# A change to a kernel

A Trainium2 kernel in raw Bass. Each change is traced through the code before it is run; then its result is given, and at the end why.

## The inputs

From the reference program:

~~~python
kernel_name = 'mk_seq_postln_d1_jaxref_r8_3904c6'
_drawn_inputs = setup_inputs
def setup_inputs(seed: int=0):
    np.random.seed(seed)
    _w = jnp.asarray
    def _L0_attn_setup():
        import jax, jax.numpy as jnp
        import numpy as np
        D_MODEL, N_HEADS, BATCH, SEQ = (128, 16, 2, 256)
        def get_freqs(seq, n_dim):
            inv_freq = 1.0 / 10000.0 ** (jnp.arange(0, n_dim, 2, dtype=jnp.float32) / n_dim)
            pos = jnp.arange(seq, dtype=jnp.float32)
            return pos[:, None] * inv_freq[None, :]
        def rope(x, freq):
            cos = jnp.cos(freq)[None, :, None, :]
            sin = jnp.sin(freq)[None, :, None, :]
            x1, x2 = (x[..., ::2], x[..., 1::2])
            r1 = x1 * cos - x2 * sin
            r2 = x1 * sin + x2 * cos
            return jnp.stack([r1, r2], axis=-1).reshape(x.shape)
        key = jax.random.key(seed)
        ks = jax.random.split(key, 5)
        w_scale = 0.01
        return {'x': jax.random.normal(ks[0], (BATCH, SEQ, D_MODEL), dtype=jnp.float32), 'qw': jax.random.normal(ks[1], (D_MODEL, D_MODEL), dtype=jnp.float32) * w_scale, 'kw': jax.random.normal(ks[2], (D_MODEL, D_MODEL), dtype=jnp.float32) * w_scale, 'vw': jax.random.normal(ks[3], (D_MODEL, D_MODEL), dtype=jnp.float32) * w_scale, 'ow': jax.random.normal(ks[4], (D_MODEL, D_MODEL), dtype=jnp.float32) * w_scale}
    _L0_attn_in = _L0_attn_setup()
    def _L0_ffn_setup():
        import jax, jax.numpy as jnp
        import numpy as np
        B, S, D, F, E, K = (4, 256, 128, 512, 4, 2)
        key = jax.random.key(seed)
        k = jax.random.split(key, 6)
        x = jax.random.normal(k[0], (B, S, D), jnp.float32)
        router_w = jax.random.normal(k[1], (D, E), jnp.float32) * D ** (-0.5)
        router_b = jnp.zeros((E,), jnp.float32)
        w1 = jax.random.normal(k[2], (E, D, F), jnp.float32) * 0.02
        w3 = jax.random.normal(k[3], (E, D, F), jnp.float32) * 0.02
        w2 = jax.random.normal(k[4], (E, F, D), jnp.float32) * 0.02
        return {'x': x, 'router_w': router_w, 'router_b': router_b, 'w1': w1, 'w3': w3, 'w2': w2}
    _L0_ffn_in = _L0_ffn_setup()
    _d = {'L0_attn_x': _L0_attn_in['x'], 'L0_attn_qw': _L0_attn_in['qw'], 'L0_attn_kw': _L0_attn_in['kw'], 'L0_attn_vw': _L0_attn_in['vw'], 'L0_attn_ow': _L0_attn_in['ow'], 'L0_ffn_router_w': _L0_ffn_in['router_w'], 'L0_ffn_router_b': _L0_ffn_in['router_b'], 'L0_ffn_w1': _L0_ffn_in['w1'], 'L0_ffn_w3': _L0_ffn_in['w3'], 'L0_ffn_w2': _L0_ffn_in['w2']}
    _x0 = _d['L0_attn_x']
    _d['L0_attn_x'] = jax.random.normal(jax.random.fold_in(jax.random.key(seed), 1), (2, 1024, 128), dtype=_x0.dtype)
    del _x0
    return _d
def setup_inputs(seed=0):
    import zlib
    import numpy as np
    out = dict(_drawn_inputs(seed))
    spreads = {'L0_ffn_router_b': (0.0, 0.8)}
    factors = {'L0_attn_qw': 8.0,
     'L0_attn_kw': 8.0,
     'L0_attn_vw': 8.0,
     'L0_attn_ow': 8.0,
     'L0_ffn_router_w': 8.0,
     'L0_ffn_w1': 6.408,
     'L0_ffn_w3': 6.392,
     'L0_ffn_w2': 6.372}
    for name, (base, spread) in spreads.items():
        noise = np.random.default_rng([zlib.crc32(name.encode()), seed]).standard_normal(out[name].shape)
        drawn = base * np.exp(spread * noise) if base else spread * noise
        out[name] = jnp.asarray(drawn.astype(out[name].dtype))
    for name, factor in factors.items():
        out[name] = (out[name] * factor).astype(out[name].dtype)
    return out
~~~

## The kernel

This version passes the check below. Parts that the changes do not touch are left out, as marked.

~~~python
from contextlib import ExitStack
import numpy as np
import concourse.bass as bass
from concourse import mybir
F32 = mybir.dt.float32
F32R = mybir.dt.float32r
BF16 = mybir.dt.bfloat16
ALU = mybir.AluOpType
ACT = mybir.ActivationFunctionType
AX = mybir.AxisListType
P = 128
B, S, D = 2, 1024, 128
H = 16
DH = D // H
E, F = 4, 512
T = B * S
EPS = 1e-5
GH = 4
QD = P // GH
NG = H // GH
GROUPS = B * NG
CH = 512
NC = S // CH
CHUNKS = T // CH
TI = CH // P
NB = CH // QD
KT = S // P
QROWS = 3 * DH + 2
KROWS = 3 * DH
MASKED = -1e30
FT = F // P
UNITS = E * FT
S_UNITS = [(0, j, 0) for j in range(CH // QD)]
S_UNITS += [(1, j, half) for j in range(CH // QD, S // QD) for half in range(2)]
T_UNITS = [(c, kt, h) for c in range(NC) for kt in range(TI * (c + 1)) for h in range(GH)]
NS = len(S_UNITS)
NT = len(T_UNITS)
SEG_S = [sum(u[0] == c for u in S_UNITS) for c in range(NC)]
SEG_T = [sum(u[0] == c for u in T_UNITS) for c in range(NC)]
NPV = NT // GH
SB = 3
TB = 3
HB = 4
PB = 3
C_STEPS = 15
C_FROM, C_EVERY = 4, 3
PROJ_FIRST = 6
PROJ_AT = (6, 14, 20)
V_AT = (10, 17, 19)
S_LATE, S_EARLY = 0, 3
MROWS_AT, NORM_AT, MROWS0_AT, NORM0_AT = 5, 12, 19, 25
def stage_plan(with_s, with_t):
    s_units = S_UNITS if with_s else []
    t_units = [(u, 0) for u in T_UNITS[GH:]] if with_t else []
    t_units += [(u, 1) for u in T_UNITS[:GH]] if with_s else []
    def s_work(units):
        return sum(60 + min(CH, QD * (j + 1) - half * CH) for _, j, half in units)
    def t_work(units):
        return sum(60 + CH - P * max(0, kt - TI * c) for (c, kt, _), _ in units)
    plan = []
    done_s = 0
    if not with_t:
        for unit in s_units:
            if done_s in PROJ_AT:
# ... lines 65 to 71 left out
    for x, ((c, kt, h), ahead) in enumerate(t_units):
        at = T_UNITS.index((c, kt, h)) + NT * ahead
        plan.append(("T", c, kt, h, ahead))
        if not with_s and at >= C_FROM and (at - C_FROM) % C_EVERY == 0 and (at - C_FROM) // C_EVERY < C_STEPS:
            plan.append(("C", (at - C_FROM) // C_EVERY))
        part = min(1, t_work(t_units[S_LATE:x + 1]) / max(1, t_work(t_units[S_LATE:len(t_units) - S_EARLY])))
        while done_s < len(s_units) and s_work(s_units[:done_s + 1]) <= part * s_work(s_units):
            plan.append(("S", *s_units[done_s]))
            done_s += 1
        if h == GH - 1 and with_t and not with_s:
            t = at // GH - 2
            if t >= 0:
# ... lines 84 to 86 left out
        elif h == GH - 1 and with_t:
            if kt >= 1:
                plan.append(("PV", c, kt - 1))
            else:
                before = NC - 1 if ahead else c - 1
                plan.append(("PV", before, TI * (before + 1) - 1))
                plan.append(("OCOPY", before))
        if with_t and at == MROWS_AT:
            plan.append(("MROWS", NC - 1))
        if with_t and at == NORM_AT:
            plan.append(("NORM", NC - 1))
        if with_s and with_t and at == MROWS0_AT:
            plan.append(("MROWS", 0))
        if with_t and at == NORM0_AT:
            plan.append(("NORM", 0))
    assert done_s == len(s_units)
    if not with_s:
        plan += [("PV", NC - 1, KT - 2), ("PV", NC - 1, KT - 1)]
        plan.append(("OCOPY", NC - 1))
        plan.append(("NORM", NC - 1))
    plan.append(("END",))
    uses = iter(range(len(plan)))
    return [(*step, next(uses)) if step[0] in ("MROWS", "NORM") else step for step in plan]
PROLOGUE = stage_plan(True, False)
STEADY = stage_plan(True, True)
LAST = stage_plan(False, True)
SMALL_0 = sum(x[0] in ("MROWS", "NORM") for x in PROLOGUE)
SMALL = sum(x[0] in ("MROWS", "NORM") for x in STEADY)
PIECE = 3 * E * F // (GROUPS - 2)
assert NS % SB == 0 and NT % TB == 0 and NPV % PB == 0
W2_LAG = 3
EO_STEP = FT - 1 + W2_LAG
TR_STEP = Y_STEP = EO_STEP + 1
STAT_STEP = Y_STEP + UNITS - FT + 1
VAR_STEP = RSTD_STEP = STAT_STEP + 1
Z_STEP = VAR_STEP + 1
HEAD = Z_STEP + 1 - UNITS
assert C_STEPS <= UNITS and Y_STEP + UNITS > Z_STEP
def transformer_block(nc, x_tok, x_feat, qw, kw, vw, ow, router_w, router_b, w_all,
                      cos_t, sin_t, ident_d, mask_d, tri_d, out):
    nc.disable_value_cache = True
    ctx = ExitStack()
    with ctx:
        def sb(name, shape, dt=F32):
            return ctx.enter_context(nc.sbuf_tensor(name, shape, dt))
        def sem(name):
            return ctx.enter_context(nc.semaphore(name))
        bank = [ctx.enter_context(nc.psum_tensor(f"bank{i}", [P, CH], F32)) for i in range(8)]
        s_bank, t_bank, o_bank, small_bank = bank[0:3], bank[3:6], bank[6], bank[7]
        q_dram = nc.dram_tensor("q_scratch", (B * H, QROWS, S), F32).ap()
        k_dram = nc.dram_tensor("k_scratch", (B * H, QD, S), F32).ap()
        cos_sb, sin_sb = sb("cos_sb", [P, S]), sb("sin_sb", [P, S])
        ident = sb("ident", [P, P])
        mask_f = sb("mask_f", [P, QD])
        ident_b, mask_b = sb("ident_b", [P, P], BF16), sb("mask_b", [P, QD], BF16)
        tri = sb("tri", [P, 2, E * E])
        wqk = sb("wqk", [P, 4, D])
        wv, wo = sb("wv", [P, D]), sb("wo", [P, D])
        rw, rb = sb("rw", [P, E]), sb("rb", [P, E])
        xT = sb("xT", [P, T])
        x_res = sb("x_res", [P, T // P, D])
        w_raw = sb("w_raw", [P, PIECE])
        w_hi, w_lo = sb("w_hi", [P, 3 * E * F], F32R), sb("w_lo", [P, 3 * E * F], F32R)
        by_cos, by_sin = sb("by_cos", [P, 2, CH]), sb("by_sin", [P, 2, CH])
        roped = sb("roped", [P, 2, CH])
        rope_hi, rope_lo = sb("rope_hi", [P, 2, CH]), sb("rope_lo", [P, 2, CH])
        q_op = [sb(f"q_op{u}", [P, S // QD, GH, QD], F32R) for u in range(2)]
        k_op = [sb(f"k_op{u}", [P, S], F32R) for u in range(2)]
        v_op = [sb(f"v_op{u}", [P, KT, GH, QD]) for u in range(2)]
        num = sb("num", [P, PB, GH, CH])
        maxima = sb("maxima", [P, 2, S // QD])
        neg_max = [sb(f"neg_max{c}", [P, 2 * CH // QD]) for c in range(NC)]
        max_rows = [sb(f"max_rows{c}", [2 * CH // QD, P]) for c in range(NC)]
        o_sb = [sb(f"o_sb{c}", [P, CH]) for c in range(NC)]
        rden = sb("rden", [P, TI, GH])
        merged = sb("merged", [P, GROUPS + 1, S // P, QD])
        v_tok = sb("v_tok", [P, T // P, D])
        mg_w, mg_t, x1_w, x1_tw = (sb(n, [P, CH]) for n in ("mg_w", "mg_t", "x1_w", "x1_tw"))
        resid = sb("resid", [P, CH])
        x1 = xT[:, :].rearrange("p (t d) -> p t d", d=D)
        flat = [q_op[u][:, :, :, :].rearrange("p j h q -> p (j h q)") for u in range(2)]
        x1_hi, x1_lo = flat[0][:, 0:T], flat[0][:, T:2 * T]
        stats, mv = sb("stats", [P, TI, 6]), sb("mv", [P, TI, 2])
        veps, rstd, minus_half = sb("veps", [P, TI]), sb("rstd", [P, TI]), sb("minus_half", [P, TI])
        logits = sb("logits", [P, TI, E])
        gt, ge = sb("gt", [P, TI, E, E]), sb("ge", [P, TI, E, E])
        rank, chosen = sb("rank", [P, TI, E]), sb("chosen", [P, TI, E])
        top, gate_w, second = sb("top", [P, TI]), sb("gate_w", [P, TI, E]), sb("second", [P, TI])
        gates = sb("gates", [P, T // P, E])
        hid_hi, hid_lo = (flat[1][:, i * HB * CH:(i + 1) * HB * CH].rearrange("p (n t) -> p n t", n=HB)
                          for i in range(2))
        hid, silu_sb, eo_sb = num[:, 0, :, :], num[:, 1, 0:2, :], num[:, 1, 2:4, :]
        y_sb, z_sb = (num[:, 2, i, :].rearrange("p (i d) -> p i d", i=TI) for i in range(2))
        ld_proj, ld_v, ld_res, ld_small = (sem(n) for n in ("ld_proj", "ld_v", "ld_res", "ld_small"))
        ld_tab = [sem(f"ld_tab{c}") for c in range(NC)]
        ld_x = [sem(f"ld_x{ch}") for ch in range(CHUNKS)]
        ld_w = sem("ld_w")
        zeros_stored = sem("zeros_stored")
        ops_filled = sem("ops_filled")
        q_loaded = [[sem(f"q_loaded{u}{c}") for c in range(NC)] for u in range(2)]
        k_loaded = [[sem(f"k_loaded{u}{c}") for c in range(NC)] for u in range(2)]
        v_laid = [sem(f"v_laid{u}") for u in range(2)]
        rot_ready, proj_ready, turned, roped_ready, hi_ready, lo_ready = (sem(n) for n in (
            "rot_ready", "proj_ready", "turned", "roped_ready", "hi_ready", "lo_ready"))
        hilo_stored = [sem(f"hilo_stored{i}") for i in range(2)]
        v_proj, v_cleared, v_copied = (sem(n) for n in ("v_proj", "v_cleared", "v_copied"))
        s_ready, s_reduced = sem("s_ready"), sem("s_reduced")
        t_ready, t_exped = sem("t_ready"), sem("t_exped")
        masked, pv_done, o_copied = sem("masked"), sem("pv_done"), sem("o_copied")
        max_split, small_ready, small_read = sem("max_split"), sem("small_ready"), sem("small_read")
        rows_loaded = [sem(f"rows_loaded{c}") for c in range(NC)]
        dve_step, dve_turn, pool_turn = sem("dve_step"), sem("dve_turn"), sem("pool_turn")
        w_split, w_hi_done, small_cast = sem("w_split"), sem("w_hi_done"), sem("small_cast")
        c_mg, c_mgt, c_mgs, c_y, c_var, c_rstd, c_x1, c_x1t, c_hi, c_log, c_lo, c_tanh, c_store, c_top = (
            sem(n) for n in ("c_mg", "c_mgt", "c_mgs", "c_y", "c_var", "c_rstd", "c_x1", "c_x1t",
                             "c_hi", "c_log", "c_lo", "c_tanh", "c_store", "c_top"))
        c_done, c_x1s = sem("c_done"), sem("c_x1s")
        f_ab, f_silu, f_hid, f_hi, f_lo, f_eo, f_tr, f_y = (sem(n) for n in (
            "f_ab", "f_silu", "f_hid", "f_hi", "f_lo", "f_eo", "f_tr", "f_y"))
        f_w2 = sem("f_w2")
        c_step, f_step = sem("c_step"), sem("f_step")
        f_var, f_rstd, f_z = sem("f_var"), sem("f_rstd"), sem("f_z")
        out_stored = sem("out_stored")
        block = ctx.enter_context(nc.Block())
        @block.sync
        def _(sp):
            sp.sem_inc(out_stored, 16)
            for w, i in ((qw, 0), (kw, 2)):
                sp.dma_start(wqk[:, i, :], w).then_inc(ld_proj, 16)
            for ch in range(CHUNKS):
                sp.dma_start(xT[:, ch * CH:(ch + 1) * CH], x_feat[:, ch * CH:(ch + 1) * CH]).then_inc(ld_x[ch], 16)
                if ch < NC:
                    cols = slice(ch * CH, (ch + 1) * CH)
                    sp.dma_start(cos_sb[:, cols], cos_t[:, cols]).then_inc(ld_tab[ch], 16)
                    sp.dma_start(sin_sb[:, cols], sin_t[:, cols]).then_inc(ld_tab[ch], 16)
                if ch == 0:
                    sp.dma_start(wv[:, :], vw).then_inc(ld_v, 16)
            for dst, src in ((ident[:, :], ident_d), (mask_f[:, :], mask_d)):
                sp.dma_start(dst, src).then_inc(ld_small, 16)
            sp.wait_ge(ops_filled, 1)
            sp.dma_start(q_dram[:, KROWS:QROWS, :],
                         flat[0][0:B * H * 2, 0:S].bitcast(F32))\
                .then_inc(zeros_stored, 16)
            sp.wait_ge(ops_filled, 2)
            for b in range(B):
                sp.dma_start(k_dram[b * H:(b + 1) * H, KROWS:QD, :], k_op[0][:, :].bitcast(F32))\
                    .then_inc(zeros_stored, 16)
            def load_q(n, u, c):
                for h in range(GH):
                    sp.dma_start(q_op[u][h * QD:h * QD + QROWS, c * NB:(c + 1) * NB, h, :].bitcast(F32),
                                 q_dram[bass.ds(n * GH + h, 1), :, c * CH:(c + 1) * CH]
                                 .rearrange("g r t -> (g r) t")).then_inc(q_loaded[u][c], 16)
            def load_k(n, u, c):
                sp.dma_start(k_op[u][:, c * CH:(c + 1) * CH].bitcast(F32),
                             k_dram[bass.ds(n * GH, GH), :, c * CH:(c + 1) * CH]
                             .rearrange("g r t -> (g r) t")).then_inc(k_loaded[u][c], 16)
            def store(n):
# ... lines 244 to 246 left out
                heads = slice(b * H, (b + 1) * H)
                dram = k_dram if is_k else q_dram
                hi_at, lo_at = ((0, 2), 1) if is_k else ((0, 1), 2)
                sp.wait_ge(hi_ready, n + 1)
                for r in hi_at:
# ... lines 252 to 258 left out
            def stored(chunks):
                for i in range(2):
                    sp.wait_ge(hilo_stored[i], 3 * 16 * chunks)
# ... lines 262 to 278 left out
            for dst, src in ((wo[:, :], ow), (rw[:, :], router_w),
                             (tri[:, :, :], tri_d), (rb[:, :], router_b.partition_broadcast(P))):
                sp.dma_start(dst, src).then_inc(ld_small, 16)
            sp.dma_start(x_res[:, :, :], x_tok.rearrange("(t p) d -> p t d", p=P)).then_inc(ld_res, 16)
            def stage(plan, s, u, small, load=False):
                n = s - 1
                v = 1 - u
                for step in plan:
                    if step[0] == "MROWS":
                        _, c, use = step
                        to = u if (c == 0 or plan is PROLOGUE) else v
                        sp.wait_ge(small_read, small + use + 1)
                        for h in range(GH):
                            sp.dma_start(
                                q_op[to][h * QD + KROWS:h * QD + QROWS, c * NB:(c + 1) * NB, h, :].bitcast(F32),
                                max_rows[c][:, h * QD:(h + 1) * QD])\
                                .then_inc(rows_loaded[c], 16)
                    if not load:
                        continue
                    if step == ("T", 1, 0, 0, 0):
                        sp.wait_ge(t_ready, NT * n + SEG_T[0])
                        load_q(s + 1, v, 0)
                    if step == ("T", 1, TI, 0, 0):
                        sp.wait_ge(t_ready, NT * n + SEG_T[0] + TI * GH)
                        load_k(s + 1, v, 0)
                        sp.wait_ge(w_split, 1 + n)
                        sp.dma_start(w_raw[:, :], w_all[:, bass.ds(n * PIECE, PIECE)]).then_inc(ld_w, 16)
                    if step == ("END",):
                        sp.wait_ge(t_ready, NT * n + NT)
                        load_q(s + 1, v, 1)
                        load_k(s + 1, v, 1)
# ... lines 310 to 321 left out
        def _(pool):
            for credit in (w_split,):
                pool.sem_inc(credit, 1)
            pool.memset(flat[0].bitcast(F32), 0.0).then_inc(ops_filled, 1)
            pool.memset(k_op[0][:, :].bitcast(F32), 1.0).then_inc(ops_filled, 1)
            for n in range(2 * CHUNKS):
                pool.wait_ge(turned, n + 1)
# ... lines 329 to 335 left out
            def lay_v(g, b, u):
                pool.tensor_copy(v_op[u][:, :, :, 0:DH],
                                 v_tok[:, bass.ds(b * KT, KT), bass.ds(g * GH * DH, GH * DH)]
                                 .rearrange("p k (h d) -> p k h d", h=GH)).then_inc(v_laid[u], 1)
            def stage(plan, n, u, split=False):
                for step in plan:
                    if plan is STEADY and step == ("T", 1, 1, 0, 0):
                        pool.wait_ge(pv_done, PB + NPV * n)
                        lay_v((n + 1) % NG, (n + 1) // NG, u)
                    if step[0] == "C":
                        between(0, step[1], first=True)
                    if step[0] != "T":
                        continue
                    _, c, kt, h, ahead = step
                    if kt >= TI * c and h == GH - 1:
                        k = NT * ahead + T_UNITS.index((c, kt, h))
                        off = P * (kt - TI * c)
                        pool.wait_ge(t_exped, TB + NT * n + k + 1)
                        pool.sem_inc(pool_turn, 1)
                        tile = num[:, (k // GH) % PB, :, off:off + P]
                        pool.affine_select(out=tile, in_=tile, compare_op=ALU.is_ge, fill=0.0, base=0,
                                           pattern=[[0, GH], [1, P]], channel_multiplier=-1)\
                            .then_inc(masked, 1)
                    if split and step == ("T", 0, 0, GH - 1, 1):
                        pool.wait_ge(w_hi_done, n + 1)
                        pool.tensor_tensor(w_lo[:, bass.ds(n * PIECE, PIECE)], w_raw[:, :],
                                           w_hi[:, bass.ds(n * PIECE, PIECE)].bitcast(F32), ALU.subtract)\
                            .then_inc(w_split, 1)
            pool.wait_ge(v_cleared, 4)
            pool.wait_ge(v_copied, CHUNKS)
            lay_v(0, 0, 0)
            stage(PROLOGUE, -1, 0)
            with pool.Fori(0, GROUPS // 2 - 1) as i:
                stage(STEADY, i * 2, 1, split=True)
                stage(STEADY, i * 2 + 1, 0, split=True)
            stage(STEADY, GROUPS - 2, 1)
            def between(ch, r, first=False):
                if r == 3:
                    pool.wait_ge(c_var, ch + 1)
                    pool.tensor_tensor(rstd[:, :], veps[:, :], minus_half[:, :], ALU.pow).then_inc(c_rstd, 1)
            def experts(ch, n):
                if 1 <= n <= UNITS:
                    m = n - 1
                    pool.wait_ge(f_hi, ch * UNITS + m + 1)
                    pool.wait_ge(f_w2, ch * UNITS + m + 1)
                    pool.tensor_tensor(hid_lo[:, m % HB, :], hid[:, m % HB, :], hid_hi[:, m % HB, :].bitcast(F32),
                                       ALU.subtract).then_inc(f_lo, 1)
                if n == RSTD_STEP:
                    pool.wait_ge(f_var, ch + 1)
                    pool.tensor_tensor(rstd[:, :], veps[:, :], minus_half[:, :], ALU.pow).then_inc(f_rstd, 1)
# ... lines 386 to 397 left out
        @block.scalar
        def _(act):
            for credit in (c_hi, c_mgs, c_store, o_copied):
                act.sem_inc(credit, 1)
            act.wait_ge(ld_proj, 32)
            for i in (0, 2):
                pair = wqk[:, i, :].rearrange("p (n two) -> p n two", two=2)
                turn = wqk[:, i + 1, :].rearrange("p (n two) -> p n two", two=2)
                act.activation(turn[:, :, 0], pair[:, :, 1], ACT.Copy, scale=-1.0)
                act.activation(turn[:, :, 1], pair[:, :, 0], ACT.Copy).then_inc(rot_ready, 1)
            def copy_v(ch):
                act.wait_ge(v_proj, ch + 1)
                act.activation(v_tok[:, ch * TI:(ch + 1) * TI, :].rearrange("p k d -> p (k d)"),
                               bank[3][:, :], ACT.Copy).then_inc(v_copied, 1)
            for n in range(2 * CHUNKS):
                if n == 4:
                    act.wait_ge(ld_small, 16 * 2)
                    act.activation(ident_b[:, :], ident[:, :], ACT.Copy).then_inc(small_cast, 1)
                    act.activation(mask_b[:, :], mask_f[:, :], ACT.Copy).then_inc(small_cast, 1)
                if n in (PROJ_FIRST - 1, PROJ_FIRST + 1):
                    copy_v((n - PROJ_FIRST + 1) // 2)
                act.wait_ge(roped_ready, n + 1)
                if n >= 2:
                    act.wait_ge(hilo_stored[n % 2], 3 * 16 * (n // 2))
                act.activation(rope_hi[:, n % 2, :].bitcast(F32R), roped[:, n % 2, :], ACT.Copy)\
                    .then_inc(hi_ready, 1)
            copy_v(2)
            copy_v(3)
            act.sem_inc(t_exped, TB)
            def stage(plan, n, split=False):
                scale = float(DH) ** -0.5
                for step in plan:
                    if split and step == ("T", 0, 0, 0, 1):
                        act.wait_ge(ld_w, (n + 1) * 16)
                        act.activation(w_hi[:, bass.ds(n * PIECE, PIECE)], w_raw[:, :], ACT.Copy)\
                            .then_inc(w_hi_done, 1)
                    if step[0] == "T":
                        _, c, kt, h, ahead = step
                        k = NT * ahead + T_UNITS.index((c, kt, h))
                        off = P * max(0, kt - TI * c)
                        t = k // GH
                        act.wait_ge(t_ready, NT * n + k + 1)
                        if h == 0:
                            act.wait_ge(pv_done, NPV * n + t + 1)
                        act.activation(num[:, t % PB, h, off:CH], t_bank[k % TB][:, off:CH], ACT.Exp, scale=scale)\
                            .then_inc(t_exped, 1)
                    if step[0] == "OCOPY":
                        c = step[1]
                        act.wait_ge(pv_done, PB + NPV * n + (TI if c == 0 else NPV))
                        act.wait_ge(small_ready, SMALL_0 + SMALL * n + (2 if c == NC - 1 else 0))
                        act.activation(o_sb[c][:, :], o_bank[:, :], ACT.Copy).then_inc(o_copied, 1)
                    if step[0] == "C":
                        between(0, 0, 0, step[1], first=True)
            stage(PROLOGUE, -1)
            with act.Fori(0, GROUPS // 2 - 1) as i:
                stage(STEADY, i * 2, split=True)
                stage(STEADY, i * 2 + 1, split=True)
            stage(STEADY, GROUPS - 2)
            def between(ch, b, c, r, first=False):
                turns = bank[0] if first else bank[7]
                if r == 0:
                    act.wait_ge(small_read, SMALL_0 + (GROUPS - first) * SMALL)
                    act.wait_ge(c_mgt, 1 + ch)
                    act.activation(mg_w[:, :].rearrange("p (i g r) -> p i g r", i=TI, g=NG),
                                   merged[:, bass.ds(b * NG + 1, NG), bass.ds(c * TI, TI), :]
                                   .rearrange("p g i r -> p i g r"), ACT.Copy).then_inc(c_mg, 1)
                if r == 1:
                    act.wait_ge(c_mgt, 1 + ch + 1)
                    act.wait_ge(c_y, 1 + ch)
                    act.activation(mg_t[:, :], turns[:, :], ACT.Copy).then_inc(c_mgs, 1)
                if r == 7:
                    act.wait_ge(c_x1t, 1 + ch + 1)
                    act.activation(x1_hi[:, bass.ds(ch * CH, CH)], turns[:, :], ACT.Copy).then_inc(c_hi, 1)
                if r == 8:
                    act.wait_ge(c_log, 1 + ch)
                    act.wait_ge(c_lo, 1 + ch + 1)
                    act.activation(x1_tw[:, :], turns[:, :], ACT.Copy).then_inc(c_x1s, 1)
                if r == 9:
                    act.wait_ge(c_x1, 1 + ch + 1)
# ... lines 477 to 482 left out
            def experts_hi(ch, n):
                if 1 <= n <= UNITS:
                    m = n - 1
                    act.wait_ge(f_hid, ch * UNITS + m + 1 + 2)
                    act.wait_ge(f_w2, ch * UNITS + m + 1)
                    act.activation(hid_hi[:, m % HB, :], hid[:, m % HB, :], ACT.Copy).then_inc(f_hi, 1)
            def experts_silu(ch, n):
                if n < UNITS:
                    act.wait_ge(f_ab, ch * UNITS + n + 1)
                    act.wait_ge(f_hid, ch * UNITS + n + 1)
                    act.activation(silu_sb[:, n % 2, :], bank[2 * (n % 2)][:, :], ACT.Silu).then_inc(f_silu, 1)
                if n >= EO_STEP and (n - EO_STEP) % FT == 0 and n < EO_STEP + UNITS:
                    e = (n - EO_STEP) // FT
                    act.wait_ge(f_w2, ch * UNITS + (FT * (e + 1) + HB))
                    act.wait_ge(f_tr, ch * E + e + 1)
                    act.activation(eo_sb[:, e % 2, :], bank[4 + e % 2][:, :], ACT.Copy).then_inc(f_eo, 1)
            stage(LAST, GROUPS - 1)
            act.sem_inc(f_eo, 2)
            for n in range(HEAD):
                experts_hi(0, n)
# ... lines 503 to 512 left out
            for n in range(HEAD, Z_STEP + 1):
                experts_hi(CHUNKS - 1, n)
                experts_silu(CHUNKS - 1, n)
        @block.vector
        def _(dve):
            for credit in (c_lo, c_done, c_x1, c_top, f_y, f_z):
                dve.sem_inc(credit, 1)
            steps = [0]
            def step_done(ins, looped=None):
                steps[0] += 1
                ins.then_inc(dve_step, 1)
                dve.wait_ge(dve_step, steps[0])
            dve.sem_inc(s_reduced, SB)
            dve.sem_inc(f_hid, 2)
            dve.sem_inc(f_lo, HB)
            for u in range(2):
                dve.memset(v_op[u][:, :, :, :], 0.0).then_inc(v_cleared, 1)
            dve.wait_ge(v_cleared, 2)
            for u in range(2):
                dve.memset(v_op[u][:, :, :, DH:DH + 1], 1.0).then_inc(v_cleared, 1)
            def split_rope(n):
                dve.wait_ge(hi_ready, n + 1)
                if n >= 2:
                    dve.wait_ge(hilo_stored[n % 2], 3 * 16 * (n // 2))
                dve.tensor_tensor(rope_lo[:, n % 2, :].bitcast(F32R), roped[:, n % 2, :], rope_hi[:, n % 2, :],
                                  ALU.subtract).then_inc(lo_ready, 1)
            def rotate(n):
                if n < 2 * CHUNKS:
                    c = n // 2 % NC
                    cols = slice(c * CH, (c + 1) * CH)
                    pair = 4 + 2 * (n % 2)
# ... lines 544 to 555 left out
            def split_max(s, c, chain):
                m = CH // QD
                js = slice(c * m, (c + 1) * m)
                top_m = maxima[:, 0, js]
                dve.wait_ge(s_reduced, SB + NS * s + sum(SEG_S[:c + 1]))
                if c > 0:
                    dve.tensor_tensor(top_m, maxima[:, 0, js], maxima[:, 1, js], ALU.max).then_inc(dve_step, 1)
                    dve.wait_ge(dve_step, chain + 1)
                    chain = chain + 1
                dve.tensor_scalar(neg_max[c][:, 0:m].bitcast(F32R), top_m, -1.0, None, ALU.mult).then_inc(dve_step, 1)
                dve.wait_ge(dve_step, chain + 1)
                dve.scalar_tensor_tensor(neg_max[c][:, m:2 * m].bitcast(F32R), top_m, -1.0, neg_max[c][:, 0:m],
                                         ALU.mult, ALU.subtract).then_inc(max_split, 1)
            def stage(plan, s, chain, small):
                done = 0
                for step in plan:
                    if step[0] == "S":
                        _, c, j, half = step
                        k = S_UNITS.index((c, j, half))
                        lo = half * CH
                        width = min(CH, QD * (j + 1) - lo)
                        dve.wait_ge(s_ready, NS * s + k + 1)
                        dve.tensor_reduce(maxima[:, half, j:j + 1], s_bank[k % SB][:, 0:width], AX.X, ALU.max)\
                            .then_inc(s_reduced, 1)
                        done += 1
                        if done == SEG_S[0]:
                            split_max(s, 0, chain)
                            chain = chain + 1
                        if done == NS:
                            split_max(s, 1, chain)
                            chain = chain + 2
                    if step[0] == "P":
                        rotate(step[1])
                    if step[0] == "MROWS":
                        _, c, use = step
                        dve.wait_ge(small_ready, small + use + 1)
                        dve.tensor_copy(max_rows[c][:, :], small_bank[0:2 * CH // QD, 0:P]).then_inc(small_read, 1)
                    if step[0] == "NORM":
                        _, c, use = step
                        slot = s - 1 if c == NC - 1 and use < SMALL - 1 else s
                        view = small_bank[:, :].rearrange("p (i h r) -> p i h r", i=TI, h=GH)
                        dve.wait_ge(small_ready, small + use + 1)
                        dve.reciprocal(rden[:, :, :], view[:, :, :, DH]).then_inc(dve_step, 1)
                        dve.wait_ge(dve_step, chain + 1)
                        chain = chain + 1
                        dve.tensor_tensor(
                            merged[:, bass.ds(slot, 1), c * TI:(c + 1) * TI, :]
                            .rearrange("p g i (h d) -> p (g i) h d", h=GH),
                            view[:, :, :, 0:DH], rden[:, :, :].unsqueeze(3).broadcast_to([P, TI, GH, DH]),
                            ALU.mult).then_inc(small_read, 1)
                    if step[0] == "C":
                        between(0, step[1], first=True)
            CHAIN_0, CHAIN = 3, 3 + NC
            base = steps[0]
            stage(PROLOGUE, 0, base, 0)
            with dve.Fori(0, GROUPS // 2 - 1) as i:
                for u in range(2):
# ... lines 613 to 615 left out
            last_base = base + CHAIN_0 + (GROUPS - 1) * CHAIN
            def statistics(src, step_sem):
                for i in range(TI):
                    dve.bn_stats(stats[:, i, :], src(i)).then_inc(step_sem, 1)
            def variance(step_sem, chain, var_sem):
                for i in range(TI):
                    dve.wait_ge(step_sem, chain + (i + 1))
                    dve.sem_inc(dve_turn, 1)
                    dve.bn_aggr(mv[:, i, :], stats[:, i, :]).then_inc(step_sem, 1)
                dve.wait_ge(step_sem, chain + 2 * TI)
                dve.tensor_scalar(veps[:, :], mv[:, :, 1], EPS, None, ALU.add).then_inc(var_sem, 1)
            def normalise(src, dst, done_sem):
                for i in range(TI):
                    ins = dve.tensor_scalar(dst(i), src(i), mv[:, i, 0:1], rstd[:, i:i + 1], ALU.subtract, ALU.mult)
                ins.then_inc(done_sem, 1)
            def between(ch, r, first=False):
                C_CHAIN = 1 + 2 * TI + 12
                turns = bank[0] if first else bank[7]
                def then(ins, k):
                    ins.then_inc(c_step, 1)
                    dve.wait_ge(c_step, ch * C_CHAIN + k)
# ... lines 637 to 671 left out
                if r == 11:
# ... lines 673 to 677 left out
                    dve.scalar_tensor_tensor(logits[:, :, :], second[:, :].unsqueeze(2).broadcast_to([P, TI, E]), -0.5,
                                             logits[:, :, :], ALU.mult, ALU.add).then_inc(c_top, 1)
                if r == C_STEPS - 1:
                    dve.wait_ge(c_tanh, ch + 1)
# ... lines 682 to 687 left out
            def experts(ch, n):
# ... lines 689 to 713 left out
                if n == Z_STEP:
                    dve.wait_ge(out_stored, ch * 16 + 16)
                    dve.wait_ge(f_rstd, ch + 1)
                    normalise(lambda i: y_sb[:, i, :], lambda i: z_sb[:, i, :], f_z)
            dve.wait_ge(ld_small, 16 * 6)
            dve.wait_ge(ld_res, 16)
            stage(LAST, GROUPS, last_base, SMALL_0 + (GROUPS - 1) * SMALL)
# ... lines 721 to 731 left out
        def _(pe):
            for credit in (c_mgt, c_y, c_log, c_x1t):
                pe.sem_inc(credit, 1)
            pe.wait_ge(rot_ready, 2)
            def project(n):
                ch, is_k = divmod(n, 2)
                if n >= 2:
                    pe.wait_ge(turned, n - 1)
                if not is_k:
                    pe.wait_ge(ld_x[ch], 16)
                for turn in range(2):
                    ins = pe.matmul(bank[4 + 2 * (n % 2) + turn][:, :], wqk[:, 2 * is_k + turn, :],
                                    xT[:, ch * CH:(ch + 1) * CH], start=True, stop=True)
                ins.then_inc(proj_ready, 1)
            def project_v(ch):
                if ch == 0:
                    pe.wait_ge(ld_v, 16)
                else:
                    pe.wait_ge(v_copied, ch)
                for i in range(TI):
                    ins = pe.matmul(bank[3][:, i * D:(i + 1) * D],
                                    xT[:, ch * CH + i * P:ch * CH + (i + 1) * P], wv[:, :], start=True, stop=True)
                ins.then_inc(v_proj, 1)
            for n in range(PROJ_FIRST + 1):
                project(n)
                if n == PROJ_FIRST - 2:
                    project_v(0)
            pe.wait_ge(ld_small, 16 * 2)
            pe.wait_ge(small_cast, 2)
            pe.sem_inc(pv_done, PB)
            def stage(plan, s, u, turn_u, turn_v, small):
                n = s - 1
                v = 1 - u
                seen = set()
                def once(semaphore, value, key):
                    if key not in seen:
                        seen.add(key)
                        pe.wait_ge(semaphore, value)
                for step in plan:
                    if step[0] == "S":
                        _, c, j, half = step
                        k = S_UNITS.index((c, j, half))
                        once(q_loaded[u][c], turn_u * (16 * GH), ("q", c))
                        once(k_loaded[u][half], turn_u * 16, ("k", half))
                        lo = half * CH
                        width = min(CH, QD * (j + 1) - lo)
                        diagonal = QD * (j + 1) - lo <= CH
                        pe.wait_ge(s_reduced, NS * s + k + 1)
                        ins = pe.matmul(s_bank[k % SB][:, 0:width], q_op[u][:, j, :, :].rearrange("p h q -> p (h q)"),
                                        k_op[u][:, lo:lo + width], start=True, stop=not diagonal)
                        if diagonal:
                            ins = pe.matmul(s_bank[k % SB][:, width - QD:width], ident_b[:, :], mask_b[:, :],
                                            start=False, stop=True)
                        ins.then_inc(s_ready, 1)
                    if step[0] == "P":
                        if step[1] + 1 < 2 * CHUNKS:
                            project(step[1] + 1)
                        else:
                            pe.wait_ge(turned, step[1])
                    if step[0] == "V":
                        project_v(step[1])
                    if plan is PROLOGUE and step == ("T", 0, 0, 0, 1):
                        pe.wait_ge(v_copied, CHUNKS)
                    if step[0] == "T":
                        _, c, kt, h, ahead = step
                        w = u if ahead else v
                        k = NT * ahead + T_UNITS.index((c, kt, h))
                        off = P * max(0, kt - TI * c)
                        once(rows_loaded[c], (n + ahead + 1) * (16 * GH), ("m", c, ahead))
                        pe.wait_ge(t_exped, NT * n + k + 1)
                        pe.matmul(t_bank[k % TB][:, off:CH].rearrange("p (j q) -> p j q", q=QD),
                                  k_op[w][:, kt * P:(kt + 1) * P],
                                  q_op[w][:, c * NB + off // QD:(c + 1) * NB, h, :], start=True, stop=True)\
                            .then_inc(t_ready, 1)
                    if step[0] == "PV":
                        _, c, kt = step
                        t = kt + (TI if c > 0 else 0)
                        off = P * max(0, kt - TI * c)
                        once(v_laid[v], turn_v, "v")
                        if kt == 0:
# ... lines 812 to 815 left out
                        for h in range(GH):
                            ins = pe.matmul(o_bank[h * QD:(h + 1) * QD, off:CH], v_op[v][:, kt, h, :],
                                            num[:, t % PB, h, off:CH], start=kt == 0, stop=kt == TI * (c + 1) - 1,
                                            tile_position=(0, h * QD))
                        ins.then_inc(pv_done, 1)
                    if step[0] == "MROWS":
                        _, c, use = step
                        g = s if (c == 0 or plan is PROLOGUE) else n
                        pe.wait_ge(max_split, NC * g + c + 1)
                        pe.wait_ge(small_read, small + use)
                        pe.transpose(small_bank[0:2 * CH // QD, 0:P], neg_max[c][:, :], ident[:, :])\
                            .then_inc(small_ready, 1)
                    if step[0] == "NORM":
                        _, c, use = step
                        mine = c == 0 or use == SMALL - 1
                        pe.wait_ge(o_copied, 1 + NC * n + ((c + 1) if mine else 0))
                        pe.wait_ge(small_read, small + use)
                        for i in range(TI):
# ... lines 834 to 843 left out
            stage(STEADY, GROUPS - 1, 1, GROUPS // 2, GROUPS // 2, SMALL_0 + (GROUPS - 2) * SMALL)
            def between(ch, r, first=False):
                turns = bank[0] if first else bank[7]
                if r == 0:
# ... lines 848 to 869 left out
            def experts(ch, n):
# ... lines 871 to 891 left out
                if n >= TR_STEP and (n - TR_STEP) % FT == 0 and n < TR_STEP + UNITS:
# ... lines 893 to 898 left out
                    ins.then_inc(f_tr, 1)
            pe.wait_ge(s_reduced, SB + NS * GROUPS)
            pe.wait_ge(w_split, 1 + GROUPS - 2)
            pe.wait_ge(ld_small, 16 * 6)
            stage(LAST, GROUPS, 0, 0, GROUPS // 2, SMALL_0 + (GROUPS - 1) * SMALL)
            pe.wait_ge(c_top, 2)
# ... lines 905 to 917 left out
def kernel(**inputs):
# ... lines 919 to 927 left out
    row = (np.arange(D) % DH) // 2
# ... lines 929 to 941 left out
    args = [nc.dram_tensor(f"in_{n}", a.shape, mybir.dt.from_np(a.dtype), kind="ExternalInput").ap()
            for n, a in arrays.items()]
    out = nc.dram_tensor("out_tokens", (T, D), F32, kind="ExternalOutput").ap()
# ... lines 945 to 948 left out
~~~

## The check

Each version is built for the chip and then run in the instruction-level simulator with its race detector on. The run must end, and the outputs must be finite and agree with the reference within bounds. A version can fail by a data race, a semaphore race, a deadlock, NaN or inf, wrong values, a read of memory that it has not written, or a refusal by the build. The simulator fills memory that was never written with NaN and refuses most reads of bytes that still belong to an earlier tile.

## Change 1, to the kernel above

~~~diff
--- before.py
+++ after.py
@@ -28,6 +28,7 @@
 QROWS = 3 * DH + 2
 KROWS = 3 * DH
 MASKED = -1e30
+LOWEST = -3e38
 FT = F // P
 UNITS = E * FT
 S_UNITS = [(0, j, 0) for j in range(CH // QD)]
@@ -137,8 +138,6 @@
         k_dram = nc.dram_tensor("k_scratch", (B * H, QD, S), F32).ap()
         cos_sb, sin_sb = sb("cos_sb", [P, S]), sb("sin_sb", [P, S])
         ident = sb("ident", [P, P])
-        mask_f = sb("mask_f", [P, QD])
-        ident_b, mask_b = sb("ident_b", [P, P], BF16), sb("mask_b", [P, QD], BF16)
         tri = sb("tri", [P, 2, E * E])
         wqk = sb("wqk", [P, 4, D])
         wv, wo = sb("wv", [P, D]), sb("wo", [P, D])
@@ -163,6 +162,7 @@
         v_tok = sb("v_tok", [P, T // P, D])
         mg_w, mg_t, x1_w, x1_tw = (sb(n, [P, CH]) for n in ("mg_w", "mg_t", "x1_w", "x1_tw"))
         resid = sb("resid", [P, CH])
+        causal, masked_s = resid, (mg_w, mg_t, x1_w)
         x1 = xT[:, :].rearrange("p (t d) -> p t d", d=D)
         flat = [q_op[u][:, :, :, :].rearrange("p j h q -> p (j h q)") for u in range(2)]
         x1_hi, x1_lo = flat[0][:, 0:T], flat[0][:, T:2 * T]
@@ -196,7 +196,7 @@
         max_split, small_ready, small_read = sem("max_split"), sem("small_ready"), sem("small_read")
         rows_loaded = [sem(f"rows_loaded{c}") for c in range(NC)]
         dve_step, dve_turn, pool_turn = sem("dve_step"), sem("dve_turn"), sem("pool_turn")
-        w_split, w_hi_done, small_cast = sem("w_split"), sem("w_hi_done"), sem("small_cast")
+        w_split, w_hi_done, causal_cleared = sem("w_split"), sem("w_hi_done"), sem("causal_cleared")
         c_mg, c_mgt, c_mgs, c_y, c_var, c_rstd, c_x1, c_x1t, c_hi, c_log, c_lo, c_tanh, c_store, c_top = (
             sem(n) for n in ("c_mg", "c_mgt", "c_mgs", "c_y", "c_var", "c_rstd", "c_x1", "c_x1t",
                              "c_hi", "c_log", "c_lo", "c_tanh", "c_store", "c_top"))
@@ -221,7 +221,8 @@
                     sp.dma_start(sin_sb[:, cols], sin_t[:, cols]).then_inc(ld_tab[ch], 16)
                 if ch == 0:
                     sp.dma_start(wv[:, :], vw).then_inc(ld_v, 16)
-            for dst, src in ((ident[:, :], ident_d), (mask_f[:, :], mask_d)):
+            sp.wait_ge(causal_cleared, 1)
+            for dst, src in ((ident[:, :], ident_d), (causal[:, CH - QD:CH], mask_d)):
                 sp.dma_start(dst, src).then_inc(ld_small, 16)
             sp.wait_ge(ops_filled, 1)
             sp.dma_start(q_dram[:, KROWS:QROWS, :],
@@ -410,10 +411,6 @@
                 act.activation(v_tok[:, ch * TI:(ch + 1) * TI, :].rearrange("p k d -> p (k d)"),
                                bank[3][:, :], ACT.Copy).then_inc(v_copied, 1)
             for n in range(2 * CHUNKS):
-                if n == 4:
-                    act.wait_ge(ld_small, 16 * 2)
-                    act.activation(ident_b[:, :], ident[:, :], ACT.Copy).then_inc(small_cast, 1)
-                    act.activation(mask_b[:, :], mask_f[:, :], ACT.Copy).then_inc(small_cast, 1)
                 if n in (PROJ_FIRST - 1, PROJ_FIRST + 1):
                     copy_v((n - PROJ_FIRST + 1) // 2)
                 act.wait_ge(roped_ready, n + 1)
@@ -525,6 +522,7 @@
             dve.sem_inc(s_reduced, SB)
             dve.sem_inc(f_hid, 2)
             dve.sem_inc(f_lo, HB)
+            dve.memset(causal[:, 0:CH - QD], 0.0).then_inc(causal_cleared, 1)
             for u in range(2):
                 dve.memset(v_op[u][:, :, :, :], 0.0).then_inc(v_cleared, 1)
             dve.wait_ge(v_cleared, 2)
@@ -575,8 +573,16 @@
                         lo = half * CH
                         width = min(CH, QD * (j + 1) - lo)
                         dve.wait_ge(s_ready, NS * s + k + 1)
-                        dve.tensor_reduce(maxima[:, half, j:j + 1], s_bank[k % SB][:, 0:width], AX.X, ALU.max)\
-                            .then_inc(s_reduced, 1)
+                        if QD * (j + 1) - lo <= CH:
+                            if k == 0 and plan is PROLOGUE:
+                                dve.wait_ge(ld_small, 16 * 2)
+                            dve.sem_inc(dve_turn, 1)
+                            dve.tensor_tensor_reduce(masked_s[k % SB][:, 0:width], s_bank[k % SB][:, 0:width],
+                                                     causal[:, CH - width:CH], 1.0, LOWEST, ALU.add, ALU.max,
+                                                     maxima[:, half, j:j + 1]).then_inc(s_reduced, 1)
+                        else:
+                            dve.tensor_reduce(maxima[:, half, j:j + 1], s_bank[k % SB][:, 0:width], AX.X, ALU.max)\
+                                .then_inc(s_reduced, 1)
                         done += 1
                         if done == SEG_S[0]:
                             split_max(s, 0, chain)
@@ -757,7 +763,6 @@
                 if n == PROJ_FIRST - 2:
                     project_v(0)
             pe.wait_ge(ld_small, 16 * 2)
-            pe.wait_ge(small_cast, 2)
             pe.sem_inc(pv_done, PB)
             def stage(plan, s, u, turn_u, turn_v, small):
                 n = s - 1
@@ -775,14 +780,9 @@
                         once(k_loaded[u][half], turn_u * 16, ("k", half))
                         lo = half * CH
                         width = min(CH, QD * (j + 1) - lo)
-                        diagonal = QD * (j + 1) - lo <= CH
                         pe.wait_ge(s_reduced, NS * s + k + 1)
-                        ins = pe.matmul(s_bank[k % SB][:, 0:width], q_op[u][:, j, :, :].rearrange("p h q -> p (h q)"),
-                                        k_op[u][:, lo:lo + width], start=True, stop=not diagonal)
-                        if diagonal:
-                            ins = pe.matmul(s_bank[k % SB][:, width - QD:width], ident_b[:, :], mask_b[:, :],
-                                            start=False, stop=True)
-                        ins.then_inc(s_ready, 1)
+                        pe.matmul(s_bank[k % SB][:, 0:width], q_op[u][:, j, :, :].rearrange("p h q -> p (h q)"),
+                                  k_op[u][:, lo:lo + width], start=True, stop=True).then_inc(s_ready, 1)
                     if step[0] == "P":
                         if step[1] + 1 < 2 * CHUNKS:
                             project(step[1] + 1)
~~~

### Trace

**1. The hunks.**
- Adds `LOWEST = -3e38`.
- Drops `mask_f`, `ident_b`, `mask_b`.
- Aliases `causal = resid` and `masked_s = (mg_w, mg_t, x1_w)`, each [128, 512] fp32.
- Replaces `small_cast` by `causal_cleared`.
- SP waits `causal_cleared >= 1`, then loads `ident` and `mask_d` into `causal[:, 480:512]`; both increment `ld_small` by 16.
- ACT loses the `n == 4` block.
- DVE memsets `causal[:, 0:480]` to 0.
- Diagonal S units on DVE use `tensor_tensor_reduce` into `masked_s[k % 3]` and `maxima`.
- PE loses `wait_ge(small_cast, 2)` and the mask matmul; the S matmul gets `stop=True`.

**2. Constants.** `QD = 32`, `CH = 512`, `SB = 3`. `S_UNITS` holds 16 units (0, j, 0) and 32 units (1, j, half), so `NS = 48`, divisible by 3. `GROUPS = 8`, `NT = 48`, `NPV = 12`.

**3. Is `causal` fully written before its first read?** The memset covers columns 0..479 and the DMA covers 480..511; `mask_d` previously filled a [128, 32] fp32 tile, so shape and dtype fit. The first unit is k = 0 of `PROLOGUE`, (0, 0, 0), diagonal since 32 <= 512, and it waits `ld_small >= 32`. SP issues the mask DMA only after `causal_cleared >= 1`, which the memset itself increments. The chain memset, SP wait, DMA, `ld_small`, DVE wait orders both writes before the read, and later DVE reads sit behind that wait.

**4. Can the SP wait hang?** The memset follows only `sem_inc` lines on DVE and waits on nothing. `causal_cleared` has one increment and one wait at 1.

**5. Can other increments meet the new `ld_small >= 32` wait?** Four more DMAs (`wo`, `rw`, `tri`, `rb`) increment `ld_small`, issued after lines 262 to 278, which are left out. The Trainium skill, page "DMA: Bandwidth & Descriptors", warns that DMAs in flight on one semaphore can fill each other's counts. The printed PE line `pe.wait_ge(ld_small, 16 * 2)` stands before PE's first S matmul, and the DVE wait follows `s_ready >= 1`, which that matmul increments. So PE has already passed the same value before DVE reaches it, and the new wait adds no case beyond PE's. Whether SP orders the four loads behind the first two lies in the left-out lines.

**6. What leaves with the removed blocks?** ACT loses `wait_ge(ld_small, 32)`; its printed code does not read `ident`. One implied order also leaves: ACT's wait at n = 4 preceded `hi_ready` reaching 5, on which SP's `store` waits, so the first two loads had landed before SP went past that store. PE's wait remains after `project(6)`, and `project(7)` in the prologue follows it, so the stores for n = 7 still come behind it. Where the four loads fall against that store is not printed. PE still waits for `ident` before its `transpose` lines.

**7. Mask alignment.** `causal[:, CH - width:CH]` puts the mask on the last 32 of `width` columns, where the old matmul added it.
- (0, 0, 0): width 32, columns 480..511.
- (0, 15, 0): width 512, whole tile.
- (1, 16, 0): 544 > 512, plain reduce.
- (1, 16, 1): width 32, diagonal.
- (1, 31, 1): width 512, diagonal.

The condition equals the removed `diagonal`. A score plus -1e30 is finite and above -3e38, and every row keeps its own key unmasked. The call reads as out, in0, in1, scale 1.0, initial value, add, max, accumulator; its signature is not printed.

**8. Operand legality.** One PSUM tensor input and one SBUF input. The Trainium skill, page "PSUM — Partial Sum Buffer", allows at most one PSUM tensor input per VectorE instruction. All operands are fp32 and start at partition 0. The S matmul alone now opens and closes its group. Bank reuse still rests on `pe.wait_ge(s_reduced, NS * s + k + 1)` with credit 3, one increment per unit on either branch, total 3 + 48·8 = 387 as PE waits before `LAST`.

**9. Write after write on `masked_s`.** Unit k and a later unit k + 3m share a buffer, across stages too since 48 % 3 = 0. For k = 3 of stage 0: DVE waits `s_ready >= 4`; that matmul waited `s_reduced >= 4`, which is credit 3 plus unit 0's increment. The same chain holds for k = 47 against 44 and for k = 0 of the next stage against 45. The writes are ordered through PE.

**10. Accumulator state.** Is a stale maximum carried over? Each call passes `LOWEST`. `split_max` waits `s_reduced >= 3 + 48s + 16` or `+ 48` before reading `maxima`, and the increment hangs on the new instruction. The Trainium skill, page "VectorE: DVE Perf Modes", models such an op as a main part and an accumulator read; which part carries the increment the Trainium skill does not say. The next stage's write to `maxima[:, 0, 0]` follows `split_max`, whose reads of that column come before the `dve_step` waits of `split_max(s, 1)`; addresses written are unchanged.

**11. `dve_turn`.** It gains 32 increments per stage, 256 in all. No printed line waits on it; `variance` only increments it. Left-out lines of `between` and `experts` may name it.

**12. The aliases in their later role.** C steps appear only in `LAST` (`not with_s`), which has no S units.
- `mg_w`: ACT writes it at r = 0 after `small_read >= SMALL_0 + 7·SMALL`. `STEADY` has `SMALL = 4`. That count includes the `NORM` 0 of stage 7 at `at = 25` and `MROWS` 1 only in `LAST`, so this wait alone does not cover the late S units. The last diagonal write to `mg_w` is k = 45. ACT's first C step follows T unit 4 of `LAST`, which waits `t_ready`; PE issues that matmul after `pe.wait_ge(s_reduced, SB + NS * GROUPS)`. All 384 reduces have completed by then.
- `mg_t`: written at r = 1 on ACT, later in the same stream, behind the same chain.
- `x1_w`, `resid`: their writers are in left-out lines. DVE's `LAST` writes follow waits on PE results of `LAST`; the last `split_max` already waited `s_reduced >= 387` on DVE itself, so every read of `causal` is complete.

Leftover masked scores in these tiles are finite. ACT overwrites all 512 columns of `mg_w` and `mg_t`.

**13. Space.** Three small tiles go, none is added; the semaphore count is unchanged.

**14. Weighing.** No printed line yields a certain fault. The riskiest new accesses are the writes to `mg_w`, `mg_t` and `x1_w` against their reuse in `LAST`, closed by `pe.wait_ge(s_reduced, SB + NS * GROUPS)`, and the first read of `causal`, closed by `dve.wait_ge(ld_small, 16 * 2)` with SP's `causal_cleared` wait. What stays open, in order: the build's acceptance of `tensor_tensor_reduce` as called, then the order of the four later `ld_small` loads. Both lie outside the printed lines. The forecast is a pass.

Verdict before the run: it passes the check (chance of passing: 62 in 100).

### Result

The version passed the check. It also gave the right result on a Trainium2 chip.

## Why change 1 passed

A near version failed with a data race:

~~~text
RaceCondition: Single-core race (core 0)
WRITE(mg_w) without proper synchronization with prior op WRITE(mg_w) which is DVE instruction #23, but this WRITE is only synchronized with DVE instructions through #18.
Prior Instruction I-3346 : DVE TENSOR_TENSOR_REDUCE_ADD_MAX out=[dt.float32@mg_w_set:[[512, 128], [1, 32]], dt.float32@maxima_set:[[64, 128], [1, 1]]] in=[dt.float32@bank0_set:[[512, 128], [1, 32]], dt.float32@resid_set+480:[[512, 128], [1, 32]], -300000000000000000000000000000000000000, 1] isa_opcode=174 verify=True op_name=TENSOR_TENSOR_REDUCE_ADD_MAX rd1_en=True subdim=0 shape=CustomDveShape.TTSS imm2=0.0 row=1 perf_max=0 stateful=False 
[cut]
~~~

From that version to this one:

~~~diff
--- before.py
+++ after.py
@@ -163,5 +163,5 @@
         mg_w, mg_t, x1_w, x1_tw = (sb(n, [P, CH]) for n in ("mg_w", "mg_t", "x1_w", "x1_tw"))
         resid = sb("resid", [P, CH])
-        causal, masked_s = resid, mg_w
+        causal, masked_s = resid, (mg_w, mg_t, x1_w)
         x1 = xT[:, :].rearrange("p (t d) -> p t d", d=D)
         flat = [q_op[u][:, :, :, :].rearrange("p j h q -> p (j h q)") for u in range(2)]
@@ -578,5 +578,5 @@
                                 dve.wait_ge(ld_small, 16 * 2)
                             dve.sem_inc(dve_turn, 1)
-                            dve.tensor_tensor_reduce(masked_s[:, 0:width], s_bank[k % SB][:, 0:width],
+                            dve.tensor_tensor_reduce(masked_s[k % SB][:, 0:width], s_bank[k % SB][:, 0:width],
                                                      causal[:, CH - width:CH], 1.0, LOWEST, ALU.add, ALU.max,
                                                      maxima[:, half, j:j + 1]).then_inc(s_reduced, 1)
~~~

The most fragile new access is the elementwise output of `tensor_tensor_reduce`, a scratch tile that is written by every diagonal S unit. The message reports two writes to `mg_w`: the prior one is DVE instruction #23, and the later one is only synchronized through #18. The prior one has width 32, `bank0` and `resid_set+480`, which fits unit k = 0. The later writer is cut from the message; it is likely unit k = 1, since the near version wrote `masked_s[:, 0:width]` with `masked_s = mg_w` for every diagonal unit.

The rule comes from the message: the checker wants a wait or an explicit drain that orders two VectorE writes to the same bytes, even though both are on one engine. Unit k waits `s_ready >= NS * s + k + 1`, and its matmul waited `pe.wait_ge(s_reduced, NS * s + k + 1)`. With the credit `dve.sem_inc(s_reduced, SB)`, that proves only that unit k - 3 has finished. Unit 1 needs `s_reduced >= 2`, which the credit of 3 already meets, so unit 0 is not covered.

`masked_s[k % SB]` over `(mg_w, mg_t, x1_w)` puts the reuse distance at exactly 3, or a multiple, so the chain that protects `s_bank[k % SB]` also orders these writes. Since 48 % 3 = 0, this holds across stages. Whether the shared tile would harm a chip run is not run; the Trainium skill does not say for a same-engine write after write.

The trace in hindsight. Step 9 decided it: k = 3 waits through PE for `s_reduced >= 4`, credit 3 plus unit 0's increment. Its pair "k = 47 against 44" is wrong: unit 44 is (1, 30, 0), a plain reduce that writes no `masked_s` tile. The writer of `x1_w` before unit 47 is unit 41, which the same wait covers.

Step 12 is loose in "`MROWS` 1 only in `LAST`": `if with_t and at == MROWS_AT` also holds in `STEADY`, and it is one of the four steps counted in `SMALL = 4`. There it serves the previous stage's maxima (`g = s if (c == 0 or plan is PROLOGUE) else n`), so the phrase is true only of the `MROWS` 1 for stage 7's maxima, which does fall in `LAST`. The conclusion rested on `pe.wait_ge(s_reduced, SB + NS * GROUPS)`, 387, and stands.

Steps 5, 6, 11 and the `x1_w` and `resid` part of step 12 rested on left-out lines; step 7 guessed the call's signature. The result settles that the build accepts the call, that no `ld_small` race is reported, and that the maxima read by `split_max` are good enough for correct outputs.

To carry over. When a fused VectorE op adds a scratch output to a loop paced by a credited semaphore, compute which earlier unit the existing wait proves finished, and check that the scratch tile is reused no sooner than that distance.
